# A change to a kernel

A Trainium2 kernel in raw Bass. Each change is traced through the code before it is run; then its result is given, and at the end why.

## The inputs

The reference program's inputs, by name, type and shape:

~~~text
x: float32 [8, 2048, 64]
adj: float32 [8, 2048, 2048]
nodemask: float32 [8, 2048]
L0_gnn_U: float32 [2048, 16]
L0_gnn_w_scale: float32 []
L1_gnn_W0: float32 [64, 128]
L1_gnn_b0: float32 [128]
L1_gnn_W1: float32 [128, 128]
L1_gnn_b1: float32 [128]
L1_gnn_W2: float32 [128, 128]
L1_gnn_b2: float32 [128]
L1_gnn_Wout: float32 [128, 64]
L1_gnn_bout: float32 [64]
L2_gnn_weight: float32 [64, 64]
L2_gnn_bias: float32 [64]
L3_gnn_weight: float32 [64, 64]
L3_gnn_bias: float32 [64]
L3_gnn_gamma: float32 [64]
L3_gnn_beta: float32 [64]
~~~

## The kernel

This version passes the check below. Parts that the changes do not touch are left out, as marked.

~~~python
import concourse.bass as bass
from concourse import mybir
from contextlib import ExitStack
F32 = mybir.dt.float32
F16 = mybir.dt.float16
BF16 = mybir.dt.bfloat16
ALU = mybir.AluOpType
ACT = mybir.ActivationFunctionType
AX = mybir.AxisListType
P = 128
B, N, C, H = 8, 2048, 64, 128
T = N // P
TP = T // 2
W = 512
HALF = T // 2
Q = N // W
TQ = W // P
R = 16
NC_ = T * C
LAYERS = 3
LN_EPS = 1e-5
DEG_EPS = 1e-12
BN_EPS = 1e-5
NORM_FLOOR = 1e-12
def build(nc, x_in, adj, mask_in, ut, wscale, w0, w1, w2, wout, l2w, l3w, b0, b1, b2, bout, l2b, l3b,
          gamma, beta, ident_in, fold_in, pick_in, out):
    ctx = ExitStack()
    with ctx:
        def sb(name, shape, dt=F32):
            return ctx.enter_context(nc.sbuf_tensor(name, shape, dt))
        def sem(name):
            return ctx.enter_context(nc.semaphore(name))
        def sems(name, n):
            return [sem(f"{name}{i}") for i in range(n)]
        y_all = nc.dram_tensor("y_all", (B, P, NC_), F32).ap()
        x3_all = nc.dram_tensor("x3_all", (B, P, NC_), F32).ap()
# ... lines 37 to 43 left out
        ht = sb("ht", [P, N])
# ... lines 45 to 66 left out
        deg = sb("deg", [P, 2, 2])
        half_neg = sb("half_neg", [P, HALF])
        d = sb("d", [P, T])
        wd = sb("wd", [P, T])
        mean = sb("mean", [P, T])
        rstd = sb("rstd", [P, 2, T])
        w0row = rows[:, 0, 0:H]
        tmp = rows[:, :, :].rearrange("p a w -> p (a w)")
        sq = gate[:, :, :].rearrange("p a w -> p (a w)")
        ysq = ht[:, 0:NC_]
        k_slot = pair[:, :, :, :].rearrange("p s h n -> p s (h n)").bitcast(F32)
        acc = ctx.enter_context(nc.psum_tensor("acc", [P, Q, W], F32))
        side = ctx.enter_context(nc.psum_tensor("side", [P, 2, 2, W], F32))
        turn, uu = side[:, :, 0, :], side[:, :, 1, :]
        consts_in = sem("consts_in")
        const_made = sem("const_made")
        b0_in = sem("b0_in")
        u_step = sem("u_step")
        col_in = sems("col_in", Q)
# ... lines 86 to 106 left out
        proj = sem("proj")
# ... lines 108 to 116 left out
        e_sum = sem("e_sum")
        res_step = sem("res_step")
        res_done = sem("res_done")
        cent_sum = sem("cent_sum")
        cent_mean = sem("cent_mean")
        cent_x = sem("cent_x")
        e_sq = sem("e_sq")
        e_var = sem("e_var")
        e_veps = sem("e_veps")
        e_rstd = sem("e_rstd")
        e_x = sem("e_x")
        x_hi = sem("x_hi")
        x_lo = sem("x_lo")
        y_bias = sem("y_bias")
        y_sq = sem("y_sq")
        y_var = sem("y_var")
        y_floor = sem("y_floor")
        y_rstd = sem("y_rstd")
        y_done = sem("y_done")
# ... lines 136 to 146 left out
        EPI = 3
        HC = HALF * C
        def half(ap, h):
            return ap[:, h * HC:(h + 1) * HC]
        def tiles(ap, h):
            return half(ap, h).rearrange("p (t c) -> p t c", c=C)
        def spread(ap, h):
            return ap[:, h * HALF:(h + 1) * HALF].unsqueeze(2).broadcast_to([P, HALF, C])
        def over_tiles(ap, n, w):
            return ap.unsqueeze(1).broadcast_to([P, n, w])
        def at_q(part_, i, q):
            return at[:, part_, bass.ds(i, 1), q * W:(q + 1) * W].rearrange("p a w -> p (a w)")
        def natural(e, h):
            bank = acc[:, h, :] if e == 3 else turn[:, h, :]
            return bank.rearrange("p (t c) -> p t c", c=C)
        def ring_block(s, q):
            return row_ring[:, q, :] if s == 0 else col_ring[:, q, :, :].rearrange("p t c -> p (t c)")
        PRODS = Q - 1 + Q
        N_CONSTS = 1 + P // R + 6 + 6 + 2 + 5 + 1 + 1
        W0_STEP = 14
        U_STEPS = W0_STEP + 3 * 4
        FINAL_MU = 1 + B + 3
        FINAL_HEAD = FINAL_MU + 3 * B + 3
        FINAL_STEPS = 10
        OPEN = 1
        OPEN_K = 2
        def start_at_one(eng, *opened):
            for s in opened:
                eng.sem_inc(s, OPEN)
        block = ctx.enter_context(nc.Block())
        @block.sync
        def _(sp):
            def blocks(b, i, col_free, row_free):
                for q in range(Q):
                    for free, count in col_free:
                        sp.wait_ge(free[q], count)
                    sp.dma_start(col_ring[:, q, :, :],
                                 adj[bass.ds(b, 1), q * W:(q + 1) * W, bass.ds(i * P, P)]
                                 .rearrange("a (t p) c -> p (a t) c", p=P)).then_inc(col_in[q], 16)
                    for free, count in row_free:
                        sp.wait_ge(free[q], count)
                    sp.dma_start(row_ring[:, q, :], row_block(b, i, q)).then_inc(row_in[q], 16)
            def row_block(b, i, q):
                return adj[bass.ds(b, 1), bass.ds(i * P, P), q * W:(q + 1) * W].rearrange("a p c -> p (a c)")
            with sp.Fori(0, B) as b:
                last = [(row_lo, b * T + OPEN)]
                blocks(b, 0, last, last)
                sp.wait_ge(x3_out, (b + 1) * 16)
                sp.wait_ge(x_lo, b * 6 + OPEN)
                sp.dma_start(x[:, :], x_in[bass.ds(b, 1), :, :].rearrange("a p n -> p (a n)")).then_inc(x_in_done, 16)
                with sp.Fori(1, T) as i:
                    blocks(b, i, [(turned, b * T + i + OPEN)], [(row_used, b * T + i + OPEN)])
                for s in range(2):
                    for q in range(Q):
                        sp.wait_ge((row_used if s == 0 else turned)[q], (b + 1) * T + OPEN)
                        sp.dma_start(ring_block(s, q), row_block(b, s, q)).then_inc((row_in if s == 0 else col_in)[q], 16)
                with sp.Fori(1, TP) as jj:
                    for s in range(2):
                        for q in range(Q):
                            sp.wait_ge(row_lo[q], b * T + jj * 2 + s - 1 + OPEN)
                            sp.dma_start(ring_block(s, q), row_block(b, jj * 2 + s, q))\
                              .then_inc((row_in if s == 0 else col_in)[q], 16)
            yf = at[:, 0, 0:8, :].rearrange("p a n -> p (a n)").bitcast(F32)
            xf = at[:, 0, 8:16, :].rearrange("p a n -> p (a n)").bitcast(F32)
            sp.wait_ge(y_out, 16 * (B + 1))
            sp.wait_ge(x3_out, 16 * (B + 1))
            sp.wait_ge(at_used, B * T + T)
            for b in range(B):
                sp.dma_start(yf[:, b * NC_:(b + 1) * NC_], y_all[b]).then_inc(fy_in[b], 16)
            for b in range(B):
                sp.dma_start(xf[:, b * NC_:(b + 1) * NC_], x3_all[b]).then_inc(fx_in[b], 16)
            for b in range(B):
                sp.wait_ge(f_dve, FINAL_HEAD + FINAL_STEPS * (b + 1))
                sp.dma_start(out[b], xf[:, b * NC_:(b + 1) * NC_]).then_inc(f_out, 16)
            sp.wait_ge(f_out, 16 * B)
        @block.tensor
        def _(pe):
            def unit(b, i, q):
                n = b * T + i
                pe.wait_ge(col_in[q], (b * (T + TP) + i + 1) * 16)
                before, more = (q + 2) % Q, int(q >= 2)
                pe.wait_ge(at_lo[before], n + more + OPEN)
                for t in range(TQ):
                    mm = nc.tensor.transpose(turn[:, q % 2, t * P:(t + 1) * P], col_ring[:, q, t, :], ident[:, :])
                mm.then_inc(turned[q], 1)
                pe.wait_ge(gated[before], n + more + OPEN)
                nc.tensor.matmul(uu[:, q % 2, :], ul[:, bass.ds(i * P, P)], ur[:, q * W:(q + 1) * W],
                                 start=True, stop=True).then_inc(uu_done[q], 1)
            def k_product(n, s, q, first=False, last=False):
                pe.wait_ge(v_done, n + 1)
                mm = nc.tensor.matmul(acc[0:C, q, :], v[:, s, :], k_slot[:, s, q * W:(q + 1) * W],
                                      start=first, stop=last)
                mm.then_inc(k_used[q], 1)
            def project(e, weights, c):
                k = C if e == 0 else P
                for t in range(c * TQ, (c + 1) * TQ):
                    mm = nc.tensor.matmul(natural(e, t // HALF)[:, t % HALF, :], ht[0:k, t * P:(t + 1) * P],
                                          weights, start=True, stop=True)
                if c % 2:
                    mm.then_inc(proj, 1)
            def project_all(e, b, weights):
                for c in range(Q):
                    pe.wait_ge(evac, (b * 4 + e) * Q + (Q if e == 3 else c + 1))
                    project(e, weights, c)
            def hidden(b, c):
                pe.wait_ge(evac, (b * 4 + 1) * Q + c + 1)
                nc.tensor.matmul(uu[:, c % 2, :], w0s[:, :], ht[:, c * W:(c + 1) * W], start=True, stop=True)\
                  .then_inc(hid_mm, 1)
            def messages(b, k, c):
# ... lines 256 to 263 left out
                mm.then_inc(msg_mm, 1)
            def agg_step(b, k, c, j, start=False, stop=False):
                s = k - 1
                hi = pair[:, s, 0, bass.ds(j * P, P)]
                lo = pair[:, s, 1, bass.ds(j * P, P)]
                nc.tensor.matmul(acc[:, c, :], hi, at_q(0, j, c), start=start, stop=False)
                nc.tensor.matmul(acc[:, c, :], hi, at_q(1, j, c), start=False, stop=False)
                return nc.tensor.matmul(acc[:, c, :], lo, at_q(0, j, c), start=False, stop=stop)
            def aggregate(b, k, c):
                agg_step(b, k, c, 0, start=True)
                with pe.Fori(1, T - 1, 2) as j:
                    agg_step(b, k, c, j)
                    agg_step(b, k, c, j + 1)
                agg_step(b, k, c, T - 1, stop=True).then_inc(agg, 1)
            def aggregate_tiles(b, k, c, g):
                for j in range(g * TQ, (g + 1) * TQ):
                    mm = agg_step(b, k, c, j, start=(j == 0), stop=(j == T - 1))
                if g == Q - 1:
                    mm.then_inc(agg, 1)
            def first_aggregates(b, k, between):
# ... lines 284 to 290 left out
                for g in range(2, Q):
                    pe.wait_ge(msg_lo, (b * 2 + k - 1) * Q + g + 1)
                    for c in range(2):
                        aggregate_tiles(b, k, c, g)
            def x_step(i, c, h, start=False, stop=False):
                xi = xs[:, bass.ds(i, 1), :].rearrange("p a c -> p (a c)")
                return nc.tensor.matmul(acc[:, c, :], xi, at_q(h, i, c), start=start, stop=stop)
            def x_steps(c, lo, hi):
# ... lines 299 to 305 left out
                if hi == T:
                    for k in range(2):
                        x_step(T - 1, c + k, 0)
                        x_step(T - 1, c + k, 1, stop=True).then_inc(agg, 1)
            def row_product(b, i, s, first=False, last=False):
                for q in range(Q):
                    pe.wait_ge(row_lo[q], b * T + i + 1 + OPEN)
# ... lines 313 to 318 left out
                mm.then_inc(slot_used[s], 1)
            def at_product(i, first=False):
                for q in range(Q):
                    x_step(i, q, 0, start=first)
                    mm = x_step(i, q, 1)
                mm.then_inc(at_used, 1)
            def at_products(lo, hi):
                with pe.Fori(lo, hi) as i:
                    at_product(i)
            def layer_3(b, more):
                pe.wait_ge(x_lo, b * 6 + 5 + OPEN)
                at_product(0, first=True)
                at_products(1, 4)
                if more:
                    for q in range(Q):
                        unit(b + 1, 0, q)
                at_products(4, 8)
                pe.wait_ge(x_lo, b * 6 + 6 + OPEN)
                at_product(8)
                if more:
                    for q in range(Q):
                        unit(b + 1, 1, q)
                at_products(9, T)
                for t in range(T):
                    mm = nc.tensor.matmul(acc[:, t // TQ, t % TQ * P:(t % TQ + 1) * P], xs[:, t, :], ident16[:, :],
                                          start=False, stop=(t % TQ == TQ - 1))
                    if t % TQ == TQ - 1:
                        mm.then_inc(prod, 1)
                project_all(3, b, l3ws[:, :])
                if more:
                    pe.wait_ge(y_bias, (b + 1) * 2 + OPEN)
            def two_stripes(b, jj, first):
                n = b * T + jj * 2
                for q, (s, before) in enumerate(((0, 2), (0, 2), (1, 1), (1, 1))):
                    unit(b, jj * 2, q)
                    k_product(n - before, s, (q + 2) % Q, first=(first and before == 2))
                for q, (s, before) in enumerate(((1, 2), (1, 2), (0, 1), (0, 1))):
                    unit(b, jj * 2 + 1, q)
                    k_product(n + 1 - before, s, (q + 2) % Q)
            def layers_0_to_2(b):
                n = b * T
                k_product(n, 0, 0, first=True)
                k_product(n, 0, 1, first=True)
                two_stripes(b, 1, True)
                with pe.Fori(2, TP) as jj:
                    two_stripes(b, jj, False)
                for q in (2, 3):
                    k_product(n + T - 2, 0, q)
                for q in range(Q):
                    k_product(n + T - 1, 1, q, last=True)
                pe.wait_ge(at_lo[3], (b + 1) * T + OPEN)
                project_all(0, b, fold[:, :])
                pe.wait_ge(x_lo, b * 6 + 1 + OPEN)
                pe.wait_ge(gated[3], (b + 1) * T + OPEN)
                x_steps(0, 0, HALF)
                pe.wait_ge(x_lo, b * 6 + 2 + OPEN)
                x_steps(0, HALF, T)
                x_steps(2, 0, HALF)
                hidden(b, 0)
                hidden(b, 1)
                x_steps(2, HALF, HALF + 3)
                messages(b, 1, 0)
                messages(b, 1, 1)
                x_steps(2, HALF + 3, T)
                first_aggregates(b, 1, [[lambda: hidden(b, 2), lambda: hidden(b, 3)],
                                        [lambda: messages(b, 1, 2), lambda: messages(b, 1, 3)]])
                aggregate(b, 1, 2)
                messages(b, 2, 0)
                messages(b, 2, 1)
                aggregate(b, 1, 3)
                messages(b, 2, 2)
                first_aggregates(b, 2, [[lambda: messages(b, 2, 3)], []])
                aggregate(b, 2, 2)
                pe.wait_ge(msg_f, (b + 1) * 2 * Q)
                for c in range(Q):
                    if c == 2:
                        aggregate(b, 2, 3)
                    pe.wait_ge(relu, (b * LAYERS + 2) * Q + c + 1)
                    project(1, wouts[:, :], c)
                pe.wait_ge(x_lo, b * 6 + 3 + OPEN)
                row_product(b, 0, 0, first=True)
                row_product(b, 1, 1)
                with pe.Fori(1, TP // 2) as jj:
                    row_product(b, jj * 2, 0)
                    row_product(b, jj * 2 + 1, 1)
                pe.wait_ge(x_lo, b * 6 + 4 + OPEN)
                row_product(b, HALF, 0)
                row_product(b, HALF + 1, 1)
                with pe.Fori(TP // 2 + 1, TP - 1) as jj:
                    row_product(b, jj * 2, 0)
                    row_product(b, jj * 2 + 1, 1)
                row_product(b, T - 2, 0)
                row_product(b, T - 1, 1, last=True)
                project_all(2, b, l2ws[:, :])
            start_at_one(pe, *turned, *slot_used)
            for used in k_used:
                pe.sem_inc(used, OPEN_K)
            pe.sem_inc(at_used, T)
            pe.wait_ge(u_step, W0_STEP - 1)
            pe.wait_ge(const_made, 1)
            for i in range(2):
                for q in range(Q):
                    unit(0, i, q)
            pe.wait_ge(b0_in, 32)
            pe.wait_ge(u_step, U_STEPS)
            with pe.Fori(0, B - 1) as b:
                layers_0_to_2(b)
                layer_3(b, True)
            layers_0_to_2(B - 1)
            layer_3(B - 1, False)
            yf = at[:, 0, 0:8, :].rearrange("p a n -> p (a n)").bitcast(F32)
            sqf = at[:, 1, 0:8, :].rearrange("p a n -> p (a n)").bitcast(F32)
            pe.wait_ge(f_dve, 1)
            pe.wait_ge(const_made, 2)
            nc.tensor.matmul(turn[:, 0, 0:1], all_ones[:, :], d[:, 0:1], start=True, stop=True).then_inc(f_pe, 1)
            for b in range(B):
                pe.wait_ge(f_dve, 2 + b)
# ... lines 436 to 448 left out
        def _(act):
            def head(b, i, q):
                n = b * T + i
                act.wait_ge(turned[q], n + 1 + OPEN)
                if q == 0:
                    act.wait_ge(at_used, n + 1)
                nc.scalar.activation(at_q(0, i, q), turn[:, q % 2, :], ACT.Copy).then_inc(at_hi[q], 1)
                act.wait_ge(uu_done[q], n + 1)
                act.wait_ge(k_done[(q + 2) % Q], n + int(q >= 2) + OPEN)
                nc.scalar.activation(gate[:, q % 2, :], uu[:, q % 2, :], ACT.Sigmoid).then_inc(gated[q], 1)
            def k_sum(n, s, q):
                act.wait_ge(k_done[q], n + 1 + OPEN)
                k = k_slot[:, s, q * W:(q + 1) * W]
                nc.scalar.activation(k, k, ACT.Copy, accum_out=part[:, s, q:q + 1]).then_inc(k_summed, 1)
            def pair_of_stripes(b, jj, last):
                for s in range(2):
                    i = jj * 2 + s
                    head(b, i, 1)
                    head(b, i, 2)
                    k_sum(b * T + i, s, 0)
                    head(b, i, 3)
                    if not (last and s == 1):
                        head(b, i + 1, 0)
                    k_sum(b * T + i, s, 2)
            def norm_steps(b, e):
                for h in range(2):
                    act.wait_ge(e_sum, b * 2 * EPI + 2 * e + h + 1)
                    nc.scalar.activation(half(sq, h), half(tmp, h), ACT.Square).then_inc(e_sq, 1)
            def x_high(b, e):
                keep = C - 1 if e == 0 else C
                for h in range(2):
                    act.wait_ge(e_x, b * 2 * EPI + 2 * e + h + 1)
                    nc.scalar.activation(xs[:, h * HALF:(h + 1) * HALF, 0:keep], tiles(x, h)[:, :, 0:keep], ACT.Copy)\
                      .then_inc(x_hi, 1)
            def evacuate(b, e, c):
                if e == 0:
                    act.wait_ge(k_used[c], (b + 1) * T + OPEN_K)
                elif e == 1:
                    act.wait_ge(agg, b * LAYERS * Q + c + 1)
                elif e == 2:
                    if c < Q - 1:
                        act.wait_ge(prod, b * PRODS + c + 1)
                    else:
                        act.wait_ge(slot_used[1], (b + 1) * TP + OPEN)
                else:
                    act.wait_ge(prod, b * PRODS + Q - 1 + c + 1)
                rows_ = slice(0, C if e == 0 else P)
                nc.scalar.activation(ht[rows_, c * W:(c + 1) * W], acc[rows_, c, :], ACT.Copy).then_inc(evac, 1)
            def rectify(b, k, c):
                if k == 0:
                    act.wait_ge(hid_mm, b * Q + c + 1)
                else:
                    act.wait_ge(agg, (b * LAYERS + k) * Q + c + 1)
                nc.scalar.activation(ht[:, c * W:(c + 1) * W], uu[:, c % 2, :] if k == 0 else acc[:, c, :],
                                     ACT.Relu).then_inc(relu, 1)
            def message_high(b, k, c):
                act.wait_ge(msg_f, (b * 2 + k - 1) * Q + c + 1)
                nc.scalar.activation(pair[:, k - 1, 0, c * W:(c + 1) * W], rows[:, c % 2, :], ACT.Copy).then_inc(msg_hi, 1)
            def row_high(b, jj, s, q):
                act.wait_ge((row_in if s == 0 else col_in)[q], (b * (T + TP) + T + jj + 1) * 16)
                if q == 0:
                    act.wait_ge(agg, (b * LAYERS + 2 + s) * Q)
                    act.wait_ge(slot_used[s], b * TP + jj + OPEN)
                nc.scalar.activation(pair[:, s, 0, q * W:(q + 1) * W], ring_block(s, q), ACT.Copy).then_inc(row_hi[q], 1)
            def layers_0_to_2(b):
                head(b, 2, 0)
                with act.Fori(1, TP - 1) as jj:
                    pair_of_stripes(b, jj, False)
                pair_of_stripes(b, TP - 1, True)
                for c in range(Q):
                    evacuate(b, 0, c)
                norm_steps(b, 0)
                x_high(b, 0)
                for c in range(0, Q, 2):
                    evacuate(b, 1, c)
                    evacuate(b, 1, c + 1)
                    rectify(b, 0, c)
                    rectify(b, 0, c + 1)
                    message_high(b, 1, c)
                    message_high(b, 1, c + 1)
                rectify(b, 1, 0)
                rectify(b, 1, 1)
                rectify(b, 1, 2)
                message_high(b, 2, 0)
                message_high(b, 2, 1)
                rectify(b, 1, 3)
                message_high(b, 2, 2)
                message_high(b, 2, 3)
                for q in range(Q):
                    row_high(b, 0, 0, q)
                for c in range(Q):
                    rectify(b, 2, c)
                norm_steps(b, 1)
                x_high(b, 1)
                for q in range(Q):
                    row_high(b, 0, 1, q)
                with act.Fori(1, TP) as jj:
                    for s in range(2):
                        for q in range(Q):
                            row_high(b, jj, s, q)
                for c in range(Q):
                    evacuate(b, 2, c)
                norm_steps(b, 2)
                x_high(b, 2)
                act.dma_start(x3_all[bass.ds(b, 1), :, :].rearrange("a p n -> p (a n)"), x[:, :]).then_inc(x3_out, 16)
            def layer_3(b, more):
                if more:
                    head(b + 1, 0, 0)
                    pair_of_stripes(b + 1, 0, True)
                for c in range(Q):
                    evacuate(b, 3, c)
                act.wait_ge(proj, (b + 1) * 8)
                for h in range(2):
                    act.wait_ge(y_bias, b * 2 + h + 1 + OPEN)
                    nc.scalar.activation(half(ysq, h), half(y, h), ACT.Square).then_inc(y_sq, 1)
                act.wait_ge(y_done, b * 2 + 2)
                act.dma_start(y_all[bass.ds(b, 1), :, :].rearrange("a p n -> p (a n)"), y[:, :]).then_inc(y_out, 16)
            start_at_one(act, *gated)
            act.sem_inc(x3_out, 16)
            act.sem_inc(y_out, 16)
            act.dma_start(pick[:, :], pick_in).then_inc(consts_in, 16)
            for g in range(P // R):
                act.dma_start(ht[g * R:(g + 1) * R, :], ut).then_inc(consts_in, 16)
            for dst, src in ((ident, ident_in), (fold, fold_in), (w1s, w1), (w2s, w2), (wouts, wout), (mask, mask_in)):
                act.dma_start(dst[:, :], src).then_inc(consts_in, 16)
# ... lines 574 to 579 left out
            for n, v in enumerate((bout, l2b, l3b, gamma, beta)):
                act.dma_start(cbias[:, n, :], v.partition_broadcast(P)).then_inc(consts_in, 16)
            act.dma_start(wsc[:, :], wscale.partition_broadcast(P)).then_inc(consts_in, 16)
            act.dma_start(w0row, w0[C - 1, :].partition_broadcast(P)).then_inc(consts_in, 16)
            act.wait_ge(consts_in, N_CONSTS * 16)
            nc.scalar.activation(ident16[:, :], ident[:, :], ACT.Copy).then_inc(const_made, 1)
            head(0, 0, 0)
            pair_of_stripes(0, 0, True)
            act.wait_ge(u_step, W0_STEP)
            for h in range(2):
                act.dma_start(w0s[(h + 1) * C - 1:(h + 1) * C, :], b0.rearrange("(a h) -> a h", a=1)).then_inc(b0_in, 16)
            with act.Fori(0, B - 1) as b:
                layers_0_to_2(b)
                layer_3(b, True)
            layers_0_to_2(B - 1)
            layer_3(B - 1, False)
            xf = at[:, 0, 8:16, :].rearrange("p a n -> p (a n)").bitcast(F32)
            sqf = at[:, 1, 0:8, :].rearrange("p a n -> p (a n)").bitcast(F32)
            with act.Fori(0, B) as b:
                act.wait_ge(f_dve, FINAL_HEAD + FINAL_STEPS * b + 7)
                nc.scalar.activation(sqf[:, bass.ds(b * NC_, NC_)], xf[:, bass.ds(b * NC_, NC_)], ACT.Square)\
                  .then_inc(f_act, 1)
        @block.vector
        def _(dve):
            def unit(b, jj, s, q):
                i = jj * 2 + s
                n = b * T + i
                dve.wait_ge(row_in[q], (b * (T + TP) + i + 1) * 16)
                dve.wait_ge(at_hi[q], n + 1)
                if q == 0:
                    dve.wait_ge(slot_used[s], b * TP + OPEN)
                dve.wait_ge(k_used[q], n - 1 + OPEN_K)
                k = k_slot[:, s, q * W:(q + 1) * W]
                nc.vector.tensor_tensor(k, row_ring[:, q, :], turn[:, q % 2, :], ALU.add).then_inc(row_used[q], 1)
                nc.vector.tensor_tensor(at_q(1, i, q), turn[:, q % 2, :], at_q(0, i, q), ALU.subtract)\
                  .then_inc(at_lo[q], 1)
                if q % 2:
                    dve.wait_ge(row_used[q], n + 1 + OPEN)
                    dve.wait_ge(gated[q], n + 1 + OPEN)
                    nc.vector.scalar_tensor_tensor(k, k, 1.0, gate[:, 1, :], ALU.mult, ALU.mult,
                                                   accum_out=part[:, s, q:q + 1]).then_inc(k_done[q], 1)
            def degree(n, s):
                for q in (1, 3):
                    dve.wait_ge(k_done[q], n + 1 + OPEN)
                dve.wait_ge(k_summed, (n + 1) * 2)
                nc.vector.tensor_reduce(deg[:, s, 0:1], part[:, s, :], AX.X, ALU.add).then_inc(deg_sum, 1)
                dve.wait_ge(deg_sum, n + 1)
                nc.vector.tensor_scalar(deg[:, s, 1:2], deg[:, s, 0:1], 0.5, DEG_EPS, ALU.mult, ALU.max)\
                  .then_inc(deg_done, 1)
            def centre_x(b):
                dve.wait_ge(x_in_done, (b + 1) * 16)
                nc.vector.tensor_reduce(mean[:, :], x[:, :].rearrange("p (t c) -> p t c", c=C), AX.X, ALU.add)\
                  .then_inc(cent_sum, 1)
                dve.wait_ge(cent_sum, b + 1)
                nc.vector.tensor_scalar(mean[:, :], mean[:, :], -1.0 / C, None, ALU.mult).then_inc(cent_mean, 1)
                dve.wait_ge(cent_mean, b + 1)
                for h in range(2):
                    ins = nc.vector.tensor_tensor(tiles(res, h), tiles(x, h), spread(mean, h), ALU.add)
                ins.then_inc(cent_x, 1)
            def norm(b, e):
                nth = b * 2 * EPI + 2 * e + 1
                for h in range(2):
                    dve.wait_ge(proj, b * 8 + 2 * e + h + 1)
                    if e == 0:
                        nc.vector.tensor_tensor(tiles(tmp, h), natural(e, h), spread(wd, h), ALU.mult).then_inc(e_scaled, 1)
                    elif e == 1:
                        m = mask[:, bass.ds(b * T + h * HALF, HALF)].unsqueeze(2).broadcast_to([P, HALF, C])
                        nc.vector.tensor_tensor(tiles(tmp, h), natural(e, h), m, ALU.mult).then_inc(e_scaled, 1)
                    if e < 2:
                        dve.wait_ge(e_scaled, b * 4 + 2 * e + h + 1)
                    if e == 0:
                        dve.wait_ge(cent_x, b + 1)
                    elif h == 0:
                        dve.wait_ge(res_done, b * 2 + e)
                    nc.vector.tensor_tensor(half(tmp, h), half(tmp, h) if e < 2 else turn[:, h, :], half(res, h),
                                            ALU.add).then_inc(e_sum, 1)
                for h in range(2):
                    r = rstd[:, 0, h * HALF:(h + 1) * HALF]
                    dve.wait_ge(e_sq, nth + h)
                    nc.vector.tensor_reduce(r, tiles(sq, h), AX.X, ALU.add).then_inc(e_var, 1)
                    dve.wait_ge(e_var, nth + h)
                    nc.vector.tensor_scalar(r, r, 1.0 / C, LN_EPS, ALU.mult, ALU.add).then_inc(e_veps, 1)
                for h in range(2):
                    dve.wait_ge(e_rstd, nth + h)
                    nc.vector.tensor_tensor(tiles(x, h), tiles(tmp, h), spread(rstd[:, 1, :], h), ALU.mult).then_inc(e_x, 1)
            def x_low(b, e):
                keep = C - 1 if e == 0 else C
                for h in range(2):
                    dve.wait_ge(x_hi, b * 6 + 2 * e + h + 1)
                    s = slice(h * HALF, (h + 1) * HALF)
                    if e == 0:
                        nc.vector.memset(xs[:, s, C - 1:C], 1.0)
                        nc.vector.memset(xs[:, s, P - 1:P], 0.0)
                    nc.vector.tensor_tensor(xs[:, s, C:C + keep], tiles(x, h)[:, :, 0:keep], xs[:, s, 0:keep],
                                            ALU.subtract).then_inc(x_lo, 1)
            def message(b, k, c):
                n = (b * 2 + k - 1) * Q + c
                dve.wait_ge(msg_mm, n + 1)
                nc.vector.tensor_tensor(rows[:, c % 2, :].rearrange("p (t h) -> p t h", h=H),
                                        turn[:, c % 2, :].rearrange("p (t h) -> p t h", h=H),
                                        over_tiles(bias[:, k - 1, :], TQ, H), ALU.add).then_inc(msg_f, 1)
                dve.wait_ge(msg_f, n + 1)
                dve.wait_ge(msg_hi, n + 1)
                cols = slice(c * W, (c + 1) * W)
                nc.vector.tensor_tensor(pair[:, k - 1, 1, cols], rows[:, c % 2, :], pair[:, k - 1, 0, cols],
                                        ALU.subtract).then_inc(msg_lo, 1)
            def row_low(b, i, s, q):
                dve.wait_ge(row_hi[q], b * T + i + 1)
                cols = slice(q * W, (q + 1) * W)
                nc.vector.tensor_tensor(pair[:, s, 1, cols], ring_block(s, q), pair[:, s, 0, cols], ALU.subtract)\
                  .then_inc(row_lo[q], 1)
            def stripe(b, jj, s):
                for q in range(Q):
                    unit(b, jj, s, q)
                degree(b * T + jj * 2 + s, s)
            def layers_0_to_2(b):
                with dve.Fori(1, TP) as jj:
                    for s in range(2):
                        stripe(b, jj, s)
                dve.wait_ge(v_done, (b + 1) * T)
                nc.vector.tensor_scalar(wd[:, :], d[:, :], wsc[:, :], 0.5, ALU.mult, ALU.mult).then_inc(wd_done, 1)
                dve.wait_ge(wd_done, b + 1)
                norm(b, 0)
                x_low(b, 0)
                for k in range(1, LAYERS):
                    for c in range(Q):
                        message(b, k, c)
                for q in range(Q):
                    row_low(b, 0, 0, q)
                norm(b, 1)
                x_low(b, 1)
                for q in range(Q):
                    row_low(b, 1, 1, q)
                with dve.Fori(1, TP) as jj:
                    for s in range(2):
                        for q in range(Q):
                            row_low(b, jj * 2 + s, s, q)
                norm(b, 2)
                x_low(b, 2)
            def layer_3(b, more):
                if more:
                    centre_x(b + 1)
                    for s in range(2):
                        stripe(b + 1, 0, s)
                for h in range(2):
                    dve.wait_ge(proj, b * 8 + 6 + h + 1)
                    if h == 0:
                        dve.wait_ge(y_out, (b + 1) * 16)
                    nc.vector.tensor_tensor(tiles(y, h), natural(3, h), over_tiles(cbias[:, 2, :], HALF, C),
                                            ALU.add).then_inc(y_bias, 1)
                for h in range(2):
                    r = rstd[:, 0, h * HALF:(h + 1) * HALF]
                    dve.wait_ge(y_sq, b * 2 + h + 1)
                    nc.vector.tensor_reduce(r, tiles(ysq, h), AX.X, ALU.add).then_inc(y_var, 1)
                    dve.wait_ge(y_var, b * 2 + h + 1)
                    nc.vector.tensor_scalar(r, r, NORM_FLOOR ** 2, None, ALU.max).then_inc(y_floor, 1)
                for h in range(2):
                    dve.wait_ge(y_rstd, b * 2 + h + 1)
                    nc.vector.tensor_tensor(tiles(y, h), tiles(y, h), spread(rstd[:, 1, :], h), ALU.mult)\
                      .then_inc(y_done, 1)
            start_at_one(dve, *row_used, *row_lo, *at_lo, k_done[1], k_done[3], x_lo, y_bias)
            u = [0]
            def u_next(ins):
                u[0] += 1
                ins.then_inc(u_step, 1)
                dve.wait_ge(u_step, u[0])
            u_next(nc.vector.memset(ones[:, :], 1.0))
            u_next(nc.vector.memset(half_neg[:, :], -0.5))
            dve.wait_ge(consts_in, N_CONSTS * 16)
            u1 = pair[:, 0, 0, :].bitcast(BF16)
            u_next(nc.vector.tensor_copy(u1, ht[:, :]))
            for lr, dst in ((0, ul), (1, ur)):
                u_next(nc.vector.tensor_scalar(dst[:, :], u1, pick[:, 3 * lr:3 * lr + 1], None, ALU.mult))
            for n in (1, 2):
                u_next(nc.vector.tensor_tensor(ht[:, :], ht[:, :], u1, ALU.subtract))
                u_next(nc.vector.tensor_copy(u1, ht[:, :]))
                for lr, dst in ((0, ul), (1, ur)):
                    u_next(nc.vector.scalar_tensor_tensor(dst[:, :], u1, pick[:, 3 * lr + n:3 * lr + n + 1],
                                                          dst[:, :], ALU.mult, ALU.add))
            u_next(nc.vector.tensor_tensor(w0s[:, :], w0s[:, :], w0row, ALU.subtract))
            for w in (wouts[:, :], l2ws[:, :], cbias[:, 0, :], cbias[:, 1, :]):
                u_next(nc.vector.tensor_reduce(csum[:, 0:1], w, AX.X, ALU.add))
                u_next(nc.vector.tensor_scalar(csum[:, 1:2], csum[:, 0:1], -1.0 / C, None, ALU.mult))
                u_next(nc.vector.tensor_scalar(w, w, csum[:, 1:2], None, ALU.add))
            assert u[0] == U_STEPS
            centre_x(0)
            for s in range(2):
                stripe(0, 0, s)
            with dve.Fori(0, B - 1) as b:
                layers_0_to_2(b)
                layer_3(b, True)
            layers_0_to_2(B - 1)
            layer_3(B - 1, False)
            yf = at[:, 0, 0:8, :].rearrange("p a n -> p (a n)").bitcast(F32)
            xf = at[:, 0, 8:16, :].rearrange("p a n -> p (a n)").bitcast(F32)
            sqf = at[:, 1, 0:8, :].rearrange("p a n -> p (a n)").bitcast(F32)
            step = [0]
            def link(ins, wait=True):
                step[0] += 1
                ins.then_inc(f_dve, 1)
                if wait:
                    dve.wait_ge(f_dve, step[0])
            def graph(ap, b):
                return ap[:, bass.ds(b * NC_, NC_)]
            def graph_tiles(ap, b):
                return graph(ap, b).rearrange("p (t c) -> p t c", c=C)
            def graph_mask(b):
                return mask[:, bass.ds(b * T, T)].unsqueeze(2).broadcast_to([P, T, C])
# ... lines 788 to 808 left out
            for b in range(B):
# ... lines 810 to 819 left out
                dve.wait_ge(f_act, b + 1)
                link(nc.vector.tensor_reduce(r, graph_tiles(sqf, b), AX.X, ALU.add))
                link(nc.vector.tensor_scalar(r, r, 1.0 / C, LN_EPS, ALU.mult, ALU.add))
                dve.wait_ge(f_pool, b + 2)
                link(nc.vector.tensor_tensor(graph_tiles(xf, b), graph_tiles(xf, b),
                                             rstd[:, 1, :].unsqueeze(2).broadcast_to([P, T, C]), ALU.mult))
        @block.gpsimd
        def _(pool):
            def k_even(n, s, q):
                pool.wait_ge(row_used[q], n + 1 + OPEN)
                pool.wait_ge(gated[q], n + 1 + OPEN)
                k = k_slot[:, s, q * W:(q + 1) * W]
                nc.gpsimd.tensor_tensor(k, k, gate[:, 0, :], ALU.mult).then_inc(k_done[q], 1)
            start_at_one(pool, k_done[0], k_done[2])
            pool.wait_ge(u_step, 2)
            def stripe(b, jj, s):
                n = b * T + jj * 2 + s
                k_even(n, s, 0)
                k_even(n, s, 2)
                di = d[:, bass.ds(jj * 2 + s, 1)]
                pool.wait_ge(deg_done, n + 1)
                nc.gpsimd.tensor_tensor(di, deg[:, s, 1:2], half_neg[:, 0:1], ALU.pow).then_inc(d_done, 1)
                pool.wait_ge(d_done, n + 1)
                pool.wait_ge(x_in_done, (b + 1) * 16)
                pool.wait_ge(k_used[3], n - 1 + OPEN_K)
                nc.gpsimd.tensor_tensor(v[:, s, :], x[:, bass.ds((jj * 2 + s) * C, C)],
                                        di.broadcast_to([P, C]), ALU.mult).then_inc(v_done, 1)
            def deviation(b, e):
                for h in range(2):
                    r = slice(h * HALF, (h + 1) * HALF)
                    pool.wait_ge(e_veps, b * 2 * EPI + 2 * e + h + 1)
                    nc.gpsimd.tensor_tensor(rstd[:, 1, r], rstd[:, 0, r], half_neg[:, :], ALU.pow).then_inc(e_rstd, 1)
            def residual(b, e):
                pool.wait_ge(e_x, b * 2 * EPI + 2 * e)
                all_tiles = res[:, :].rearrange("p (t c) -> p t c", c=C)
                bias_e = over_tiles(cbias[:, e - 1, :], T, C)
                if e == 1:
                    m = mask[:, bass.ds(b * T, T)].unsqueeze(2).broadcast_to([P, T, C])
                    nc.gpsimd.tensor_tensor(all_tiles, bias_e, m, ALU.mult).then_inc(res_step, 1)
                    pool.wait_ge(res_step, b + 1)
                    nc.gpsimd.tensor_tensor(res[:, :], res[:, :], x[:, :], ALU.add).then_inc(res_done, 1)
                else:
                    nc.gpsimd.tensor_tensor(all_tiles, x[:, :].rearrange("p (t c) -> p t c", c=C), bias_e,
                                            ALU.add).then_inc(res_done, 1)
            def layers_0_to_2(b):
                with pool.Fori(1, TP) as jj:
                    for s in range(2):
                        stripe(b, jj, s)
                deviation(b, 0)
                residual(b, 1)
                deviation(b, 1)
                residual(b, 2)
                deviation(b, 2)
            def layer_3(b, more):
                if more:
                    for s in range(2):
                        stripe(b + 1, 0, s)
                for h in range(2):
                    r = slice(h * HALF, (h + 1) * HALF)
                    pool.wait_ge(y_floor, b * 2 + h + 1)
                    nc.gpsimd.tensor_tensor(rstd[:, 1, r], rstd[:, 0, r], half_neg[:, :], ALU.pow).then_inc(y_rstd, 1)
            for s in range(2):
                stripe(0, 0, s)
            with pool.Fori(0, B - 1) as b:
                layers_0_to_2(b)
                layer_3(b, True)
            layers_0_to_2(B - 1)
            layer_3(B - 1, False)
            pool.wait_ge(f_dve, FINAL_HEAD - 1)
            nc.gpsimd.tensor_tensor(ht[:, 3 * C:4 * C], ht[:, 2 * C:3 * C], half_neg[:, 0:1].broadcast_to([P, C]), ALU.pow).then_inc(f_pool, 1)
            with pool.Fori(0, B) as b:
                pool.wait_ge(f_dve, FINAL_HEAD + FINAL_STEPS * b + 9)
                nc.gpsimd.tensor_tensor(rstd[:, 1, :], rstd[:, 0, :], half_neg[:, 0:1].broadcast_to([P, T]), ALU.pow).then_inc(f_pool, 1)
def kernel(x, adj, nodemask, L0_gnn_U, L0_gnn_w_scale, L1_gnn_W0, L1_gnn_b0, L1_gnn_W1, L1_gnn_b1, L1_gnn_W2,
           L1_gnn_b2, L1_gnn_Wout, L1_gnn_bout, L2_gnn_weight, L2_gnn_bias, L3_gnn_weight, L3_gnn_bias,
# ... lines 895 to 905 left out
    def a(v):
        return np.ascontiguousarray(np.asarray(v))
# ... lines 908 to 920 left out
    args = {n: nc.dram_tensor(n, v.shape, mybir.dt.from_np(v.dtype), kind="ExternalInput").ap()
            for n, v in arrays.items()}
    out = nc.dram_tensor("out", (B, P, NC_), F32, kind="ExternalOutput").ap()
# ... lines 924 to 928 left out
~~~

## The check

Each version is built for the chip and then run in the instruction-level simulator with its race detector on. The run must end, and the outputs must be finite and agree with the reference within bounds. A version can fail by a data race, a semaphore race, a deadlock, NaN or inf, wrong values, a read of memory that it has not written, or a refusal by the build. The simulator fills memory that was never written with NaN and refuses most reads of bytes that still belong to an earlier tile.

## Change 1, to the kernel above

~~~diff
--- before.py
+++ after.py
@@ -73,7 +73,6 @@
         w0row = rows[:, 0, 0:H]
         tmp = rows[:, :, :].rearrange("p a w -> p (a w)")
         sq = gate[:, :, :].rearrange("p a w -> p (a w)")
-        ysq = ht[:, 0:NC_]
         k_slot = pair[:, :, :, :].rearrange("p s h n -> p s (h n)").bitcast(F32)
         acc = ctx.enter_context(nc.psum_tensor("acc", [P, Q, W], F32))
         side = ctx.enter_context(nc.psum_tensor("side", [P, 2, 2, W], F32))
@@ -123,6 +122,7 @@
         e_sq = sem("e_sq")
         e_var = sem("e_var")
         e_veps = sem("e_veps")
+        e_inverse = sem("e_inverse")
         e_rstd = sem("e_rstd")
         e_x = sem("e_x")
         x_hi = sem("x_hi")
@@ -346,22 +346,24 @@
                         mm.then_inc(prod, 1)
                 project_all(3, b, l3ws[:, :])
                 if more:
-                    pe.wait_ge(y_bias, (b + 1) * 2 + OPEN)
-            def two_stripes(b, jj, first):
+                    two_stripes(b + 1, 1, first=True)
+            def two_stripes(b, jj, first=False, wait_y=True):
                 n = b * T + jj * 2
                 for q, (s, before) in enumerate(((0, 2), (0, 2), (1, 1), (1, 1))):
                     unit(b, jj * 2, q)
+                    if first and q == 0:
+                        if wait_y:
+                            pe.wait_ge(y_bias, b * 2 + OPEN)
+                        k_product(n - 2, 0, 0, first=True)
+                        k_product(n - 2, 0, 1, first=True)
                     k_product(n - before, s, (q + 2) % Q, first=(first and before == 2))
                 for q, (s, before) in enumerate(((1, 2), (1, 2), (0, 1), (0, 1))):
                     unit(b, jj * 2 + 1, q)
                     k_product(n + 1 - before, s, (q + 2) % Q)
             def layers_0_to_2(b):
                 n = b * T
-                k_product(n, 0, 0, first=True)
-                k_product(n, 0, 1, first=True)
-                two_stripes(b, 1, True)
                 with pe.Fori(2, TP) as jj:
-                    two_stripes(b, jj, False)
+                    two_stripes(b, jj)
                 for q in (2, 3):
                     k_product(n + T - 2, 0, q)
                 for q in range(Q):
@@ -419,6 +421,7 @@
             for i in range(2):
                 for q in range(Q):
                     unit(0, i, q)
+            two_stripes(0, 1, first=True, wait_y=False)
             pe.wait_ge(b0_in, 32)
             pe.wait_ge(u_step, U_STEPS)
             with pe.Fori(0, B - 1) as b:
@@ -474,6 +477,10 @@
                 for h in range(2):
                     act.wait_ge(e_sum, b * 2 * EPI + 2 * e + h + 1)
                     nc.scalar.activation(half(sq, h), half(tmp, h), ACT.Square).then_inc(e_sq, 1)
+                for h in range(2):
+                    r = slice(h * HALF, (h + 1) * HALF)
+                    act.wait_ge(e_inverse, b * 2 * EPI + 2 * e + h + 1)
+                    nc.scalar.activation(rstd[:, 1, r], rstd[:, 0, r], ACT.Sqrt).then_inc(e_rstd, 1)
             def x_high(b, e):
                 keep = C - 1 if e == 0 else C
                 for h in range(2):
@@ -511,8 +518,7 @@
                     act.wait_ge(slot_used[s], b * TP + jj + OPEN)
                 nc.scalar.activation(pair[:, s, 0, q * W:(q + 1) * W], ring_block(s, q), ACT.Copy).then_inc(row_hi[q], 1)
             def layers_0_to_2(b):
-                head(b, 2, 0)
-                with act.Fori(1, TP - 1) as jj:
+                with act.Fori(2, TP - 1) as jj:
                     pair_of_stripes(b, jj, False)
                 pair_of_stripes(b, TP - 1, True)
                 for c in range(Q):
@@ -557,10 +563,13 @@
                     pair_of_stripes(b + 1, 0, True)
                 for c in range(Q):
                     evacuate(b, 3, c)
-                act.wait_ge(proj, (b + 1) * 8)
+                if more:
+                    head(b + 1, 2, 0)
                 for h in range(2):
                     act.wait_ge(y_bias, b * 2 + h + 1 + OPEN)
-                    nc.scalar.activation(half(ysq, h), half(y, h), ACT.Square).then_inc(y_sq, 1)
+                    nc.scalar.activation(half(tmp, h), half(y, h), ACT.Square).then_inc(y_sq, 1)
+                if more:
+                    pair_of_stripes(b + 1, 1, False)
                 act.wait_ge(y_done, b * 2 + 2)
                 act.dma_start(y_all[bass.ds(b, 1), :, :].rearrange("a p n -> p (a n)"), y[:, :]).then_inc(y_out, 16)
             start_at_one(act, *gated)
@@ -588,6 +597,8 @@
             act.wait_ge(u_step, W0_STEP)
             for h in range(2):
                 act.dma_start(w0s[(h + 1) * C - 1:(h + 1) * C, :], b0.rearrange("(a h) -> a h", a=1)).then_inc(b0_in, 16)
+            head(0, 2, 0)
+            pair_of_stripes(0, 1, False)
             with act.Fori(0, B - 1) as b:
                 layers_0_to_2(b)
                 layer_3(b, True)
@@ -601,12 +612,12 @@
                   .then_inc(f_act, 1)
         @block.vector
         def _(dve):
-            def unit(b, jj, s, q):
+            def unit(b, jj, s, q, first=False):
                 i = jj * 2 + s
                 n = b * T + i
                 dve.wait_ge(row_in[q], (b * (T + TP) + i + 1) * 16)
                 dve.wait_ge(at_hi[q], n + 1)
-                if q == 0:
+                if first and q == 0:
                     dve.wait_ge(slot_used[s], b * TP + OPEN)
                 dve.wait_ge(k_used[q], n - 1 + OPEN_K)
                 k = k_slot[:, s, q * W:(q + 1) * W]
@@ -659,6 +670,8 @@
                     nc.vector.tensor_reduce(r, tiles(sq, h), AX.X, ALU.add).then_inc(e_var, 1)
                     dve.wait_ge(e_var, nth + h)
                     nc.vector.tensor_scalar(r, r, 1.0 / C, LN_EPS, ALU.mult, ALU.add).then_inc(e_veps, 1)
+                    dve.wait_ge(e_veps, nth + h)
+                    nc.vector.reciprocal(r, r).then_inc(e_inverse, 1)
                 for h in range(2):
                     dve.wait_ge(e_rstd, nth + h)
                     nc.vector.tensor_tensor(tiles(x, h), tiles(tmp, h), spread(rstd[:, 1, :], h), ALU.mult).then_inc(e_x, 1)
@@ -688,14 +701,17 @@
                 cols = slice(q * W, (q + 1) * W)
                 nc.vector.tensor_tensor(pair[:, s, 1, cols], ring_block(s, q), pair[:, s, 0, cols], ALU.subtract)\
                   .then_inc(row_lo[q], 1)
-            def stripe(b, jj, s):
-                for q in range(Q):
+            def stripe(b, jj, s, first=False, start=False):
+                unit(b, jj, s, 0, first=first)
+                if not start:
+                    degree(b * T + jj * 2 + s - 1, 1 - s)
+                for q in range(1, Q):
                     unit(b, jj, s, q)
-                degree(b * T + jj * 2 + s, s)
             def layers_0_to_2(b):
-                with dve.Fori(1, TP) as jj:
+                with dve.Fori(2, TP) as jj:
                     for s in range(2):
                         stripe(b, jj, s)
+                degree((b + 1) * T - 1, 1)
                 dve.wait_ge(v_done, (b + 1) * T)
                 nc.vector.tensor_scalar(wd[:, :], d[:, :], wsc[:, :], 0.5, ALU.mult, ALU.mult).then_inc(wd_done, 1)
                 dve.wait_ge(wd_done, b + 1)
@@ -720,19 +736,23 @@
                 if more:
                     centre_x(b + 1)
                     for s in range(2):
-                        stripe(b + 1, 0, s)
+                        stripe(b + 1, 0, s, first=True, start=(s == 0))
                 for h in range(2):
                     dve.wait_ge(proj, b * 8 + 6 + h + 1)
                     if h == 0:
                         dve.wait_ge(y_out, (b + 1) * 16)
                     nc.vector.tensor_tensor(tiles(y, h), natural(3, h), over_tiles(cbias[:, 2, :], HALF, C),
                                             ALU.add).then_inc(y_bias, 1)
+                if more:
+                    stripe(b + 1, 1, 0)
                 for h in range(2):
                     r = rstd[:, 0, h * HALF:(h + 1) * HALF]
                     dve.wait_ge(y_sq, b * 2 + h + 1)
-                    nc.vector.tensor_reduce(r, tiles(ysq, h), AX.X, ALU.add).then_inc(y_var, 1)
+                    nc.vector.tensor_reduce(r, tiles(tmp, h), AX.X, ALU.add).then_inc(y_var, 1)
                     dve.wait_ge(y_var, b * 2 + h + 1)
                     nc.vector.tensor_scalar(r, r, NORM_FLOOR ** 2, None, ALU.max).then_inc(y_floor, 1)
+                if more:
+                    stripe(b + 1, 1, 1)
                 for h in range(2):
                     dve.wait_ge(y_rstd, b * 2 + h + 1)
                     nc.vector.tensor_tensor(tiles(y, h), tiles(y, h), spread(rstd[:, 1, :], h), ALU.mult)\
@@ -763,8 +783,9 @@
                 u_next(nc.vector.tensor_scalar(w, w, csum[:, 1:2], None, ALU.add))
             assert u[0] == U_STEPS
             centre_x(0)
-            for s in range(2):
-                stripe(0, 0, s)
+            for jj in range(2):
+                for s in range(2):
+                    stripe(0, jj, s, first=(jj == 0), start=(jj + s == 0))
             with dve.Fori(0, B - 1) as b:
                 layers_0_to_2(b)
                 layer_3(b, True)
@@ -832,10 +853,8 @@
                 nc.gpsimd.tensor_tensor(k, k, gate[:, 0, :], ALU.mult).then_inc(k_done[q], 1)
             start_at_one(pool, k_done[0], k_done[2])
             pool.wait_ge(u_step, 2)
-            def stripe(b, jj, s):
+            def scaled(b, jj, s):
                 n = b * T + jj * 2 + s
-                k_even(n, s, 0)
-                k_even(n, s, 2)
                 di = d[:, bass.ds(jj * 2 + s, 1)]
                 pool.wait_ge(deg_done, n + 1)
                 nc.gpsimd.tensor_tensor(di, deg[:, s, 1:2], half_neg[:, 0:1], ALU.pow).then_inc(d_done, 1)
@@ -844,11 +863,12 @@
                 pool.wait_ge(k_used[3], n - 1 + OPEN_K)
                 nc.gpsimd.tensor_tensor(v[:, s, :], x[:, bass.ds((jj * 2 + s) * C, C)],
                                         di.broadcast_to([P, C]), ALU.mult).then_inc(v_done, 1)
-            def deviation(b, e):
-                for h in range(2):
-                    r = slice(h * HALF, (h + 1) * HALF)
-                    pool.wait_ge(e_veps, b * 2 * EPI + 2 * e + h + 1)
-                    nc.gpsimd.tensor_tensor(rstd[:, 1, r], rstd[:, 0, r], half_neg[:, :], ALU.pow).then_inc(e_rstd, 1)
+            def stripe(b, jj, s, start=False):
+                n = b * T + jj * 2 + s
+                k_even(n, s, 0)
+                if not start:
+                    scaled(b, jj - 1 + s, 1 - s)
+                k_even(n, s, 2)
             def residual(b, e):
                 pool.wait_ge(e_x, b * 2 * EPI + 2 * e)
                 all_tiles = res[:, :].rearrange("p (t c) -> p t c", c=C)
@@ -862,24 +882,26 @@
                     nc.gpsimd.tensor_tensor(all_tiles, x[:, :].rearrange("p (t c) -> p t c", c=C), bias_e,
                                             ALU.add).then_inc(res_done, 1)
             def layers_0_to_2(b):
-                with pool.Fori(1, TP) as jj:
+                with pool.Fori(2, TP) as jj:
                     for s in range(2):
                         stripe(b, jj, s)
-                deviation(b, 0)
+                scaled(b, TP - 1, 1)
                 residual(b, 1)
-                deviation(b, 1)
                 residual(b, 2)
-                deviation(b, 2)
             def layer_3(b, more):
                 if more:
                     for s in range(2):
-                        stripe(b + 1, 0, s)
+                        stripe(b + 1, 0, s, start=(s == 0))
+                    stripe(b + 1, 1, 0)
                 for h in range(2):
                     r = slice(h * HALF, (h + 1) * HALF)
                     pool.wait_ge(y_floor, b * 2 + h + 1)
                     nc.gpsimd.tensor_tensor(rstd[:, 1, r], rstd[:, 0, r], half_neg[:, :], ALU.pow).then_inc(y_rstd, 1)
-            for s in range(2):
-                stripe(0, 0, s)
+                if more:
+                    stripe(b + 1, 1, 1)
+            for jj in range(2):
+                for s in range(2):
+                    stripe(0, jj, s, start=(jj + s == 0))
             with pool.Fori(0, B - 1) as b:
                 layers_0_to_2(b)
                 layer_3(b, True)
~~~

### Trace

1. Hunks in order.
 - `ysq` (a view of `ht`) goes; semaphore `e_inverse` comes.
 - PE: `two_stripes(b+1, 1, first=True)` moves into `layer_3`. It now holds the `y_bias` wait and the two opening `k_product`s. Banks touched: `acc` 0 to 3, `turn`, `uu`. PE prologue: `two_stripes(0, 1, ..., wait_y=False)`.
 - ACT: `Sqrt` from `rstd[:, 0]` to `rstd[:, 1]`. The loop starts at 2. In `layer_3`, `head(b+1, 2, 0)`, squares into `tmp`, and `pair_of_stripes(b+1, 1, False)`; the `proj` wait goes. The prologue gains stripes 2 and 3.
 - DVE: `slot_used` wait only with `first`; `reciprocal` in place; `degree` delayed to after the next stripe's unit 0; stripes 2 and 3 moved into `layer_3` and the prologue.
 - Pool: `deviation` removed; `scaled` delayed by one stripe, between the two `k_even`s; loops start at 2.

2. `tmp` as the square's target. It has 2*512 = 1024 columns = `NC_`, two halves of 512. The last reader before the write is the `e_x` multiply of `norm(b, 2)`; ACT waited on `e_x` in `x_high(b, 2)`. The square waits on `y_bias` and writes; DVE waits `y_sq` before `tensor_reduce(r, tiles(tmp, h))`. The next writer is `norm(b+1, 0)` on DVE, after `y_var` was waited. Every byte has a writer before its reader.

3. Does dropping `act.wait_ge(proj, (b + 1) * 8)` expose `ht`? It guarded the square's write into `ht`, which no longer exists. The next `ht` write on ACT is `evacuate(b+1, 0, c)`, which waits `k_used[c]` at (b+2)*T+2. Those products follow `project_all(3, ...)` on PE, and the Trainium skill's tensor-engine page states that matmuls start and complete in program order. Covered.

4. The new rstd chain. For b=0, e=0, h=0, nth=1: `e_veps` becomes 1, DVE waits 1, `reciprocal(r, r)` raises `e_inverse` to 1, ACT waits 0+0+0+1=1, `Sqrt` raises `e_rstd` to 1, DVE waits 1. For e=2, h=1 the value is b*6+6 on all of them. One engine increments each semaphore. The Trainium skill's vector page warns that same-engine read-after-write needs a semaphore; `dve.wait_ge(e_veps, nth + h)` supplies it. Both operands are fp32 SBUF, and sqrt(1/(var+eps)) equals the old power -0.5.

5. Who else touches `rstd`? Pool writes `rstd[:, 1]` in `layer_3` after `y_floor`, which follows `y_sq`, issued by ACT after its `e_x` wait; the DVE reads of `rstd[:, 1]` are therefore over. ACT's `Sqrt` for b+1 follows `act.wait_ge(y_done, b * 2 + 2)`, and `y_done` follows `y_rstd`. DVE overwrites `rstd[:, 0]` only after `e_rstd` or `y_rstd`. No pair is left unordered.

6. Could ACT now block inside `norm_steps`? Both squares are issued first; DVE needs only `e_sq` to reach `e_inverse`. For e=1, DVE needs `res_done` from `residual(b, 1)`, which waits `e_x` at b*6+2 and no longer needs `deviation`. The old `x_high` already waited for the same result. No cycle.

7. Steady stripe pipeline, middle stripe i. DVE runs unit(i,0), then `degree(i-1)`, which needs `k_summed` at 2i. ACT's `k_sum(i-1, 2)` comes right after `head(i, 0)`, and both need only `k_done[2]` of i-1. Pool runs `k_even(i,0)`, `scaled(i-1)`, `k_even(i,2)`. `scaled(i-1)` needs `deg_done` i, already on its way, and `k_used[3]` of stripe i-3. PE first needs v of i-1 after unit(i,2), whose own waits are `at_lo[0]` and `gated[0]` of i. `head(i,2)` needs `k_done[0]` of i, which Pool gives before `scaled`. The order is consistent.

8. `layer_3` order, stripes counted from batch b+1.
 - PE: unit(2,0) needs `at_lo[2]` and `gated[2]` of stripe 1, both produced before DVE's `y_bias` and ACT's evacuations. Then `y_bias` at (b+1)*2+1, i.e. all real increments through batch b, then product 0 in banks 0, 1 and 2.
 - DVE: `y_bias` twice, unit(2,0), which needs `k_used[0]` of stripe 0. That product needs v 0, which Pool makes in stripe 1.
 - ACT: `head(2,0)` before the squares; its waits are `turned[0]` of 2 and `k_done[2]` of 1.
 - `degree(1)` needs `k_sum(1,2)`, the last line of `pair_of_stripes(b+1, 0, True)`.
 - Units (2,1..3) need ACT heads issued after the squares, and the squares need only `y_bias`.

9. Second half. After stripe 2, DVE reduces `tmp` and raises `y_floor`; Pool, past `k_even(2,2)`, makes `y_rstd` and then `k_even(3,0)`. ACT's `head(3,2)` waits for that `k_even(3,0)`, while DVE's unit(3,0) waits only on `head(3,0)` and on `k_used[0]` of stripe 1. PE issues that product after unit(2,2). ACT's `head(4,0)` needs unit(4,0), the first line of PE's next loop at jj=2; PE gets there after product 2, whose v is made by `scaled(2)` in Pool's stripe 3. Then `y_done` and the DMA follow. No ring of waits.

10. Do products enter `acc` too early? `natural(3, h)` lies in banks 0 and 1, read by `y_bias`. Unit(2,0) writes only `turn[:, 0]` and `uu[:, 0]`, other banks. All `acc` products come after the `y_bias` wait, and banks 2 and 3 were evacuated before `project_all(3)`. Each bank gets exactly one `start=True` before accumulating.

11. Delayed reuse. `part[:, s]` is read by `degree(n)` after unit(n+1,0). Stripe n+2 overwrites it after `row_used[0]` of n+2 (ACT) or in DVE's unit (n+2,1), both later. `deg[:, s]` is rewritten by `degree(n+2)`, which waits `k_summed`, hence `k_even(n+2,2)`, hence Pool's `d_done` of n. `v[:, s]` waits `k_used[3]` of n-2, the last product bank of that stripe. The removed `slot_used` waits apply only to later units of a batch whose first two stripes still wait.

12. `at` for stripes 2 to 4 of b+1: `head(b+1,4,0)` asks `at_used` at (b+1)*16+5, met by `at_product(4)` with the opening T. SP loads each following block from `turned` and `row_used` as before, and the x load needs `x3_out`, issued before `layer_3`.

13. First and last trips. Prologue: ACT's `head(0,4,0)` needs PE past `b0_in` 32, whose DMAs ACT issued just before, and `U_STEPS`, finished by DVE before `centre_x`. `ul` and `ur` are complete at u_step 13. Last: `degree(15)` and `scaled(TP-1, 1)` bring `v_done` to (b+1)*16; PE's tail covers stripe 14 in banks 2 and 3 and stripe 15 everywhere. ACT trips jj=2 to 6 plus 7 match DVE's and Pool's 2 to 7.

14. Left out, at least in part: `first_aggregates`, `messages`, `row_product`, `x_steps` and the final head; the diff does not alter them. The riskiest new access is the early product into `acc` banks 0 and 1 from `layer_3`, closed by `pe.wait_ge(y_bias, b * 2 + OPEN)` with the argument b+1. The interleaved pipeline is the other risk, and its wait chains resolve. The forecast is that the version passes.

Verdict before the run: it passes the check (chance of passing: 86 in 100).

### Result

The version passed the check.

## Why change 1 passed

A near version deadlocked:

~~~text
DeadlockException: Deadlock detected!
simulate(): machine quiescent with 5 timeline(s) still parked — deadlock:
  Core 0: PE waits for ACT, ACT waits for PE.
  The program has branches, so an instruction said to be still to come may never run.
  Core 0: PE is stuck at I-490 (EventSemaphore, just after kernel.py:237): b0_in (Sem102) is 0 and must be >= 32. ACT I-3893 (DMACopy, kernel.py:601) would add 16, but comes 5 instructions after I-3886, where ACT is stuck; 1 more instruction would add to it.
[cut]
~~~

From that version to this one:

~~~diff
--- before.py
+++ after.py
@@ -596,8 +596,8 @@
             pair_of_stripes(0, 0, True)
             act.wait_ge(u_step, W0_STEP)
+            for h in range(2):
+                act.dma_start(w0s[(h + 1) * C - 1:(h + 1) * C, :], b0.rearrange("(a h) -> a h", a=1)).then_inc(b0_in, 16)
             head(0, 2, 0)
             pair_of_stripes(0, 1, False)
-            for h in range(2):
-                act.dma_start(w0s[(h + 1) * C - 1:(h + 1) * C, :], b0.rearrange("(a h) -> a h", a=1)).then_inc(b0_in, 16)
             with act.Fori(0, B - 1) as b:
                 layers_0_to_2(b)
~~~

Likeliest break: the PE/ACT hand-over in the prologue. `pair_of_stripes(0, 1, False)` has, just before its last `k_sum`, `head(b, i + 1, 0)` for stripe 4, which waits `turned[0]` at 4+1+1 = 6. PE's prologue transposes only stripes 0 to 3, bringing `turned[0]` to 1+4 = 5. The sixth comes from `two_stripes(b, jj)` at jj=2 in `layers_0_to_2`, behind `pe.wait_ge(b0_in, 32)`. So ACT must issue both `b0` DMAs before that head. Here it does, right after `act.wait_ge(u_step, W0_STEP)`, and DVE reaches step 14 without needing any stripe.

The near version put the DMAs after the pair. Its message has PE stuck with `b0_in` at 0 and ACT stuck at I-3886, before DMACopy I-3893. The message does not name ACT's semaphore; it is likely `turned[0]` in `head(0, 4, 0)`. The deciding rule comes from the code, and the message shows it: an instruction queued behind a wait cannot satisfy what that wait depends on.

In the old kernel ACT's prologue ended at stripe 1 with `last` true, so no stripe-4 head stood ahead of these DMAs. The simulator run shows nothing about a chip run, which is not run.

The trace in hindsight. The forecast was right. Step 13 decided it: `head(0,4,0)` needs PE past `b0_in`, "whose DMAs ACT issued just before". Step 14 ranked the `acc` products as riskier, without naming this order. False steps: 7, "both need only `k_done[2]` of i-1": `head(i, 0)` also waits `turned[0]`, `at_used` and `uu_done[0]`; 7 again, "whose own waits are `at_lo[0]` and `gated[0]` of i": PE's unit(i,2) also waits `col_in[2]`; 8, "its waits are `turned[0]` of 2 and `k_done[2]` of 1": `at_used` and `uu_done[0]` are waited too; 9, "waits only on `head(3,0)` and on `k_used[0]` of stripe 1": `row_in[0]` is waited as well. The pass settles the doubts on `layer_3`'s interleaving in the simulator. Step 2 took the width of `rows` from its uses, since its allocation is among the left-out lines.

To carry over. When a software pipeline's prologue is lengthened by a stage, find the look-ahead wait at its end and check that every DMA on the waiting engine's own queue that the producing engine waits for is issued ahead of that wait.
